# A change to a kernel

A Trainium2 kernel in raw Bass. Each change is traced through the code before it is run; then its result is given, and at the end why.

## The inputs

The reference program's inputs, by name, type and shape:

~~~text
x: float32 [4, 96, 64, 64]
L0_conv_ln_g: float32 [2, 96]
L0_conv_ln_b: float32 [2, 96]
L0_conv_in_w: float32 [2, 96, 384]
L0_conv_conv_w: float32 [2, 192, 4]
L0_conv_conv_b: float32 [2, 192]
L0_conv_xproj_w: float32 [2, 192, 38]
L0_conv_dt_w: float32 [2, 6, 192]
L0_conv_dt_b: float32 [2, 192]
L0_conv_A_log: float32 [2, 192, 16]
L0_conv_Dp: float32 [2, 192]
L0_conv_out_w: float32 [2, 192, 96]
L0_conv_gp_w: float32 [96, 96]
L0_conv_gp_b: float32 [96]
L0_conv_fus_w: float32 [96, 192]
L0_conv_fus_b: float32 [96]
L0_conv_bn_g: float32 [96]
L0_conv_bn_b: float32 [96]
L1_conv_in_w_a: float32 [192, 96]
L1_conv_conv_w_a: float32 [96, 1, 3, 3]
L1_conv_conv_b_a: float32 [96]
L1_conv_xproj_w_a: float32 [4, 22, 96]
L1_conv_dt_w_a: float32 [4, 96, 6]
L1_conv_dt_b_a: float32 [4, 96]
L1_conv_A_logs_a: float32 [384, 8]
L1_conv_Ds_a: float32 [384]
L1_conv_ln_g_a: float32 [96]
L1_conv_ln_b_a: float32 [96]
L1_conv_out_w_a: float32 [96, 96]
L1_conv_in_w_b: float32 [192, 96]
L1_conv_conv_w_b: float32 [96, 1, 3, 3]
L1_conv_conv_b_b: float32 [96]
L1_conv_xproj_w_b: float32 [4, 22, 96]
L1_conv_dt_w_b: float32 [4, 96, 6]
L1_conv_dt_b_b: float32 [4, 96]
L1_conv_A_logs_b: float32 [384, 8]
L1_conv_Ds_b: float32 [384]
L1_conv_ln_g_b: float32 [96]
L1_conv_ln_b_b: float32 [96]
L1_conv_out_w_b: float32 [96, 96]
L2_attn_w1: float32 [192, 96]
L2_attn_bn1_gamma: float32 [192]
L2_attn_bn1_beta: float32 [192]
L2_attn_bn1_mean: float32 [192]
L2_attn_bn1_var: float32 [192]
L2_attn_r: float32 [192, 192]
L2_attn_i: float32 [192, 192]
L2_attn_rb: float32 [192]
L2_attn_ib: float32 [192]
L2_attn_w2: float32 [96, 192]
L2_attn_bn2_gamma: float32 [96]
L2_attn_bn2_beta: float32 [96]
L2_attn_bn2_mean: float32 [96]
L2_attn_bn2_var: float32 [96]
L2_ffn_W1: float32 [384, 96]
L2_ffn_b1: float32 [384]
L2_ffn_W2: float32 [96, 384]
L2_ffn_b2: float32 [96]
L3_attn_Wqkv: float32 [96, 288]
L3_attn_bqkv: float32 [288]
L3_attn_Wff: float32 [96, 96]
L3_attn_bff: float32 [96]
L3_ffn_W1: float32 [384, 96]
L3_ffn_b1: float32 [384]
L3_ffn_W2: float32 [96, 384]
L3_ffn_b2: float32 [96]
~~~

## The kernel

This version passes the check below. Parts that the changes do not touch are left out, as marked.

~~~python
from contextlib import ExitStack
import numpy as np
import concourse.bass as bass
from concourse import mybir
F32 = mybir.dt.float32
BF16 = mybir.dt.bfloat16
F16 = mybir.dt.float16
F8 = mybir.dt.float8e5
ALU = mybir.AluOpType
ACT = mybir.ActivationFunctionType
C = 96
B = 4
HW = 64
L = HW * HW
T = 512
UNITS = B * L // T
EXP_LN = "natural_log_exp_and_others"
def wait(eng, semaphore, value):
    if isinstance(value, int) and value <= 0:
        return
    eng.wait_ge(semaphore, value)
class Phase:
    def __init__(self, nc, ctx, name):
        self.nc, self.ctx, self.name = nc, ctx, name
    def sb(self, name, shape, dt=F32):
        return self.ctx.enter_context(self.nc.sbuf_tensor(f"{self.name}_{name}", shape, dt))
    def ps(self, name, shape=(128, T), dt=F32):
# ... lines 28 to 34 stand in the diff
    HB = C // 32
    BLOCKS = 2 * HB
    G = BLOCKS * QUADS
    HG = G // 2
    RING_P = 16
    LAG = 2
    RING_H = 8
# ... lines 42 to 70 stand in the diff
        xres = p.sb("xres", [C, 2, T])
        xm = p.sb("xm", [C, T])
        sq = p.sb("sq", [C, T])
# ... lines 74 to 80 stand in the diff
        sp_ln = p.sb("sp_ln", [C, 2, T])
        sp_relu = p.sb("sp_relu", [C, 2, T])
        delta = p.sb("delta", [C, 2, T])
        du = p.sb("du", [C, 2, 2, T])
        delta_rep = p.sb("delta_rep", [128, 2, BLOCKS, T])
# ... lines 86 to 94 stand in the diff
        u_rep = [p.ps(f"u_rep{k}") for k in range(2)]
# ... lines 96 to 102 stand in the diff
        s_aexp, s_a = p.sem("aexp"), p.sem("a")
        s_xin = [p.sem("xin0"), p.sem("xin1")]
        s_xres = [p.sem("xres0"), p.sem("xres1")]
        s_mean, s_xm, s_sq, s_var = p.sem("mean"), p.sem("xm"), p.sem("sq"), p.sem("var")
        s_ln, s_rstd, s_xh, s_h, s_tail = p.sem("ln"), p.sem("rstd"), p.sem("xh"), p.sem("h"), p.sem("tail")
        s_before = p.sem("before")
        s_xz, s_raw, s_silu = p.sem("xz"), p.sem("raw"), p.sem("silu")
# ... lines 110 to 112 left out
        s_bc, s_bc_out, s_bc_rep = p.sem("bc"), p.sem("bc_out"), p.sem("bc_rep")
        s_du = p.sem("du")
        s_delta = [p.sem("delta0"), p.sem("delta1")]
        s_delta_out, s_rep_d, s_rep_u, s_dA = (
            [p.sem("delta_out0"), p.sem("delta_out1")], [p.sem("rep_d0"), p.sem("rep_d1")], p.sem("rep_u"), p.sem("dA"))
        s_dbx, s_scan, s_prod, s_carry, s_red = (p.sem("dbx"), p.sem("scan"), p.sem("prod"),
                                                 p.sem("carry"), p.sem("red"))
        s_diag = p.sem("diag")
# ... lines 121 to 151 stand in the diff
            def spread_bc(v, landed):
                sp.wait_ge(s_bc_out, landed)
                by_state = bc_rows[v].rearrange("(a n) t -> n a t", n=NB)
                for k in range(NB):
                    sp.dma_start(BC_rep[32 * k:32 * k + 32, v], by_state[k].unsqueeze(0).broadcast_to([32, 2 * QUADS, T])
                                 ).then_inc(s_bc_rep, 16)
            def store_delta(v, half, done):
                sp.wait_ge(s_delta[half], done)
                sp.dma_start(delta_rows[v, half], delta[:, half]).then_inc(s_delta_out[half], 16)
            def spread_delta(v, half, landed):
                sp.wait_ge(s_delta_out[half], landed)
                by_block = delta_rows[v, half].rearrange("(b c) t -> c b t", c=32)
                for k in range(NB):
                    sp.dma_start(delta_rep[32 * k:32 * k + 32, v, HB * half:HB * half + HB], by_block
                                 ).then_inc(s_rep_d[half], 16)
            def spread(v, done, landed):
                store_delta(v, 0, done)
                store_bc(v, done)
                spread_delta(v, 0, landed)
# ... lines 171 to 208 stand in the diff
            def mean(m, v):
                pe.wait_ge(s_xin[v], 16 * (m // 2 + 1) if isinstance(m, int) else 8 * (m - v) + 16)
                wait(pe, s_raw, 4 * m)
                nc.tensor.matmul(pre[0][0:C], centre_w[:], xin[:, v], start=True, stop=True).then_inc(s_mean, 1)
            def var(m, v):
# ... lines 214 to 257 stand in the diff
                    last = nc.tensor.matmul(y[32 * c:32 * c + 32], gather[:],
# ... lines 259 to 345 stand in the diff
            def silus(m, v):
                act.wait_ge(s_raw, 4 * m + 4)
# ... lines 348 to 359 stand in the diff
                nc.scalar.activation(sp_ln[:, half], sp_ln[:, half], ACT.Exp, scale=-1.0).then_inc(s_spe, 1)
                act.wait_ge(s_spe, 2 * m + half + 1)
                nc.scalar.activation(sp_ln[:, half], sp_ln[:, half], ACT.Ln, bias=1.0).then_inc(s_sp, 1)
# ... lines 363 to 367 left out
            def square(m):
# ... lines 369 to 371 left out
                nc.scalar.activation(xm[:], pre[0][0:C], ACT.Copy).then_inc(s_xm, 1)
                nc.scalar.activation(sq[:], pre[0][0:C], ACT.Square).then_inc(s_sq, 1)
            def evict_y(n, half):
                act.wait_ge(s_red, 2 * QUADS * n + QUADS * (half + 1))
                wait(act, s_out, n)
                nc.scalar.activation(ysk[:, half], y[:], ACT.Copy).then_inc(s_ysk, 1)
            def evict_out(n):
# ... lines 379 to 449 stand in the diff
                b, i = divmod(g, QUADS)
                dve.wait_ge(s_rep_u, BLOCKS * n + b + 1)
# ... lines 452 to 458 stand in the diff
                    elif has_next:
                        times_b(n + 1, 1 - u, 0)
                    dve.wait_ge(s_dA, G * n + s + 1)
# ... lines 462 to 468 stand in the diff
            times_b(0, 0, 0)
            bodies(dve, body)
        @block.gpsimd
        def _(pool):
            pool.wait_ge(s_set, 3)
# ... lines 474 to 478 left out
            def add_softplus(m, v, half):
                pool.wait_ge(s_sp, 2 * m + half + 1)
                wait(pool, s_delta_out[half], 16 * m)
                pool.tensor_tensor(delta[:, half], sp_relu[:, half], sp_ln[:, half], ALU.add).then_inc(s_delta[half], 1)
            def input_times_delta(m, v):
                pool.wait_ge(s_delta[0], m + 1)
                pool.wait_ge(s_delta[1], m + 1)
                wait(pool, s_rep_u, BLOCKS * (m - 1))
                pool.tensor_tensor(du[:, v], delta[:], xc[:, v], ALU.mult).then_inc(s_du, 1)
# ... lines 488 to 494 stand in the diff
                    wait(pool, s_red, 2 * QUADS * (n + (s - RING_P) // G) + QUADS * (before // HG) + before % QUADS + 1)
                    if s == 0:
# ... lines 497 to 503 stand in the diff
                    if has_ahead:
                        ahead_step(s, n + 2)
                    if has_next:
                        next_step(s, n + 1, 1 - u)
            def ahead_step(s, m):
                if s == 6:
                    normalise(m)
            def next_step(s, m, v):
                if s == 9:
                    add_softplus(m, v, 0)
                elif s == 11:
                    add_softplus(m, v, 1)
                elif s == 12:
                    input_times_delta(m, v)
            for s in range(G):
                ahead_step(s, 0)
            for s in range(G):
# ... lines 521 to 527 stand in the diff
    with nc.cleanup_on_exit(), ExitStack() as ctx:
        p = Phase(nc, ctx, name)
# ... lines 530 to 540 left out
        bias = p.sb("bias", [C, B])
# ... lines 542 to 544 left out
        scale = p.sb("scale", [C, 1])
# ... lines 546 to 560 left out
        s_w, s_x0, s_m, s_eps = p.sem("w"), [p.sem(f"x0{b}") for b in range(B)], [p.sem(f"m{b}") for b in range(B)], p.sem("eps")
        s_total, s_gp_ps, s_gp, s_b_ps, s_bias = (p.sem("total"), p.sem("gp_ps"), p.sem("gp"), p.sem("b_ps"),
                                                  p.sem("bias"))
        s_mm, s_ob, s_st, s_bn, s_ln, s_rs, s_scale, s_shift = (
            p.sem("mm"), p.sem("ob"), p.sem("st"), p.sem("bn"), p.sem("ln"), p.sem("rs"), p.sem("scale"),
# ... lines 566 to 569 left out
        s_norm, s_frame, s_out, s_zero = p.sem("norm"), p.sem("frame"), p.sem("out"), p.sem("zero")
# ... lines 571 to 680 left out
def ss2d_phase(nc, name, frames_io, x_out, proj_rows, weights, residual):
    N = 8
    D = 4
    NB = 4
    BLOCKS = C // 32
    G = 2 * BLOCKS
    GC = D * G
    R = 6
# ... lines 689 to 691 left out
    ROWS = T // HW
    P2 = HW + 2
    RING_H = 6
    RING_P = 12
    ACC = 5
    RING_A = 4
    with nc.cleanup_on_exit(), ExitStack() as ctx:
        p = Phase(nc, ctx, name)
        w_in, taps, cols, dt_b, ds_k, skip, w_proj, w_out, a_neg = (
            [p.sb(f"{what}{lay}", shape) for lay in range(2)]
            for what, shape in (("w_in", [C, 2 * C]), ("taps", [C, 9, C]), ("cols", [C, 3]), ("dt_b", [C, D]),
                                ("ds_k", [C, D]), ("skip", [C, 1]), ("w_proj", [C, D, C + 2 * N]),
                                ("w_out", [C, C]), ("a_neg", [128, GC])))
        sel = p.sb("sel", [C, BLOCKS, 128])
        gather = p.sb("gather", [128, 32])
        ident = p.sb("ident", [C, C])
# ... lines 708 to 712 left out
        xo = p.sb("xo", [C, ROWS, P2])
        xres = xo[:].rearrange("c y x -> c (y x)")[:, 0:T]
        xc = p.sb("xc", [C, 2 * L])
        Y = p.sb("Y", [C, 2 * L])
        sp_ln = p.sb("sp_ln", [C, T])
        dbc = p.sb("dbc", [C + 2 * N, 2, T])
        du = p.sb("du", [C, D, T])
        delta_rep = p.sb("delta_rep", [128, D, BLOCKS, T])
        BC_rep = p.sb("BC_rep", [128, D, 4, T])
        hs = p.sb("hs", [128, RING_H, T])
        x_dt, w_dt = ([hs[0:R, 2 * lay + v, 0:D * C].rearrange("r (k c) -> r k c", c=C) for lay in range(2)]
                      for v in range(2))
        prod = p.sb("prod", [128, RING_P, T])
        dA = p.sb("dA", [128, 4, T])
        zraw = p.sb("zraw", [C, T])
        carry = p.sb("carry", [128, (CH + 1) * GC])
# ... lines 729 to 733 left out
        pre = [p.ps(f"pre{k}") for k in range(2)]
        s_w1, s_wconv1 = p.sem("w1"), p.sem("wconv1")
        s_w, s_set, s_wconv, s_wd_ps, s_wd, s_aexp, s_a = (
            p.sem("w"), p.sem("set"), p.sem("wconv"), p.sem("wd_ps"), p.sem("wd"), p.sem("aexp"), p.sem("a"))
# ... lines 738 to 740 left out
        s_bc, s_out_rows, s_bc_rep = p.sem("bc"), p.sem("out_rows"), p.sem("bc_rep")
        s_relu, s_zr = p.sem("relu"), p.sem("zr")
        s_rep_d, s_rep_u, s_dA, s_dbx, s_scan, s_prod, s_carry, s_red = (
            p.sem("rep_d"), p.sem("rep_u"), p.sem("dA"), p.sem("dbx"), p.sem("scan"), p.sem("prod"),
            p.sem("carry"), p.sem("red"))
# ... lines 746 to 749 left out
        s_zin, s_z, s_sz, s_yg, s_xres, s_out, s_xo, s_store = (
            p.sem("zin"), p.sem("z"), p.sem("sz"), p.sem("yg"), p.sem("xres"), p.sem("out"), p.sem("xo"),
            p.sem("store"))
# ... lines 753 to 772 left out
        NW1 = 10
        s_diag = p.sem("diag")
        PRE = 3
# ... lines 776 to 800 left out
            def load_weights(lay, done, shared):
                w = weights[lay]
                for dst, src in ((w_in[lay], "in_w"), (taps[lay], "taps"), (cols[lay], "cols"), (dt_b[lay], "dt_b"),
                                 (ds_k[lay], "ds"), (x_dt[lay], "x_dt"), (w_dt[lay], "w_dt"), (w_out[lay], "w_out"),
                                 (a_neg[lay], "a_log")) + shared:
                    sp.dma_start(dst[:], w[src]).then_inc(done, 16)
                sp.dma_start(w_proj[lay][:, :, C:C + 2 * N], w["bc"]).then_inc(done, 16)
# ... lines 808 to 911 left out
            def delta_weights(lay):
                for k in range(D):
                    wait(pe, s_wd, D * lay + k)
                    nc.tensor.matmul(y[:, 0:C], x_dt[lay][:, k], w_dt[lay][:, k], start=True, stop=True
                                     ).then_inc(s_wd_ps, 1)
# ... lines 917 to 921 left out
            def convolve(lay, first, end, v=0, bank=pre[1]):
                for t in range(first, end):
                    dy, dx = divmod(t, 3)
                    last = nc.tensor.matmul(split(bank[0:C]), taps[lay][:, t], slabs[v][:, dy:dy + ROWS, dx:dx + HW],
                                            start=(t == 0), stop=(t == 8))
                if end == 9:
                    last.then_inc(s_conv, 1)
            def project(lay, k, image, r, all_rows):
                if k:
                    pe.wait_ge(s_xc, all_rows)
                nc.tensor.matmul(split(pre[0][0:C + 2 * N]), w_proj[lay][:, k], by_direction(xc, image, r, k),
                                 start=True, stop=True).then_inc(s_dd, 1)
# ... lines 934 to 941 left out
            def project_z(f, lay):
                pe.wait_ge(s_zin, 16 * (f + 1))
                nc.tensor.matmul(split(pre[1][0:C]), w_in[lay][:, C:2 * C], zin[:, :, 1:HW + 1], start=True, stop=True
                                 ).then_inc(s_z, 1)
            def project_out(f, lay):
                pe.wait_ge(s_yg, f + 1)
                if lay == 1:
                    pe.wait_ge(s_xres, 16 * (f - NA + 1))
                    nc.tensor.matmul(pre[1][0:C], ident[:], xres, start=True, stop=False)
                nc.tensor.matmul(pre[1][0:C], w_out[lay][:], xm[:], start=lay == 0, stop=True).then_inc(s_out, 1)
# ... lines 952 to 1088 left out
            def softplus_begin(lay, j, k):
                act.wait_ge(s_dd, j + 1)
                wait(act, s_delta, j)
                nc.scalar.activation(sp_ln[:], pre[0][0:C], ACT.Abs, bias=dt_b[lay][:, k:k + 1]).then_inc(s_spa, 1)
                wait(act, s_out_rows, 16 * (j - 1))
                wait(act, s_du, j - 1)
                nc.scalar.activation(dbc[0:C, k % 2], pre[0][0:C], ACT.Relu, bias=dt_b[lay][:, k:k + 1]).then_inc(s_relu, 1)
# ... lines 1096 to 1110 left out
            def evict_out(f, lay):
                act.wait_ge(s_out, f + 1)
                wait(act, s_store, 16 * f)
                if lay == 0:
                    nc.scalar.activation(xo[:, :, 1:HW + 1], split(pre[1][0:C]), ACT.Copy).then_inc(s_xo, 1)
                else:
                    nc.scalar.activation(xres, pre[1][0:C], ACT.Copy).then_inc(s_xo, 1)
# ... lines 1118 to 1122 left out
            def affine(f, lay):
                act.wait_ge(s_xh, f + 1)
                nc.scalar.activation(xm[:], xm[:], ACT.Identity, bias=cols[lay][:, 2:3], scale=cols[lay][:, 1:2]
                                     ).then_inc(s_yn, 1)
# ... lines 1127 to 1233 left out
            def conv_weights(lay, done):
                nc.vector.reduce_sum(skip[lay][:], ds_k[lay][:], axis=mybir.AxisListType.X)
                for t in range(9):
                    last = nc.vector.tensor_tensor(taps[lay][:, t], w_in[lay][:, 0:C], taps[lay][:, t], ALU.mult)
                last.then_inc(done, 1)
# ... lines 1239 to 1331 left out
            def gate(f):
                pool.wait_ge(s_yn, f + 1)
                pool.wait_ge(s_sz, f + 1)
                pool.tensor_tensor(xm[:], xm[:], zraw[:], ALU.mult).then_inc(s_yg, 1)
# ... lines 1336 to 1371 left out
RING = 4
def skewed(eng, parts):
    def at(t, u):
        for lag, step in parts:
            if not isinstance(t, int) or 0 <= t - lag < UNITS:
                step(t - lag, (u - lag) % RING)
# ... lines 1378 to 1386 left out
class TokenNorm:
    RING = 6
# ... lines 1389 to 1399 left out
        self.s_set = p.sem("lnset")
# ... lines 1401 to 1405 left out
    def later_loads(self, sp, source, first, end=B):
# ... lines 1407 to 1472 left out
def ffn_phase(nc, name, x_in, x_out, w):
    HID = 4 * C
# ... lines 1475 to 1486 left out
        w1 = p.sb("w1", [C, HID])
# ... lines 1488 to 1511 left out
        s_w, s_wq, s_bq, s_set = p.sem("w"), p.sem("wq"), p.sem("bq"), p.sem("set")
# ... lines 1513 to 1516 left out
        s_h8, s_out, s_o16, s_y16, s_res, s_store = (
            p.sem("h8set"), p.sem("out"), p.sem("o16"), p.sem("y16set"), p.sem("res"), p.sem("store"))
# ... lines 1519 to 1652 left out
        s_w, s_ones, s_zero, s_bff = p.sem("w"), p.sem("ones"), p.sem("zero"), p.sem("bff")
# ... lines 1654 to 1656 left out
        s_o, s_res, s_store = p.sem("o"), p.sem("res"), p.sem("store")
# ... lines 1658 to 1777 left out
        self.first = [p.ps(f"first{k}") for k in range(2)]
        self.second = [p.ps(f"second{k}") for k in range(2)]
        self.s_first, self.s_mid = p.sem("first"), p.sem("mid")
        self.s_second, self.s_res = p.sem("second"), p.sem("res")
        self.s_store = [p.sem(f"store{k}") for k in range(2)]
# ... lines 1783 to 1837 left out
        w1 = p.sb("w1", [C + 1, HID2])
# ... lines 1839 to 1844 left out
        scale = p.sb("scale", [C + 1, HID2])
# ... lines 1846 to 1851 left out
        s_w, s_eps, s_ones = p.sem("w"), p.sem("epsset"), p.sem("ones")
# ... lines 1853 to 1926 left out
def fourier_mid_phase(nc, name, spectrum, scratch, w):
    RING = 3
# ... lines 1929 to 1934 left out
        src = p.sb("src", [128, RING, NC8, HID2])
# ... lines 1936 to 1938 left out
        first = [p.ps(f"first{k}") for k in range(4)]
        z_ps = [p.ps(f"z{k}") for k in range(2)]
        second = [p.ps(f"second{k}") for k in range(2)]
        s_w = p.sem("w")
        s_in = [p.sem(f"in{k}") for k in range(RING)]
        s_first, s_mid, s_zps, s_z, s_second, s_res = (p.sem("first"), p.sem("mid"), p.sem("zps"), p.sem("z"),
                                                       p.sem("second"), p.sem("res"))
        s_store = [p.sem(f"store{k}") for k in range(2)]
# ... lines 1947 to 1984 left out
            def project(c, a):
                n = 2 * c + a
                pe.wait_ge(s_mid, PAIRS * c + 2 * a + 2)
                wait(pe, s_z, n - 1)
                for i in range(4):
                    for h in range(2):
                        last = nc.tensor.matmul(z_ps[a][:, i * C:(i + 1) * C], mid[:, c % 2, 2 * a + i // 2, i % 2, h],
                                                w2[:, h], start=(h == 0), stop=(h == 1))
                last.then_inc(s_zps, 1)
# ... lines 1994 to 2039 left out
def fourier_out_phase(nc, name, x_in, x_out, spectrum, w):
    RING = 4
    with nc.cleanup_on_exit(), ExitStack() as ctx:
# ... lines 2043 to 2045 left out
        src = p.sb("src", [128, RING, NC8, C])
# ... lines 2047 to 2050 left out
        scale = p.sb("scale", [C, 1])
# ... lines 2052 to 2055 left out
        s_w, s_eps, s_ln, s_rs, s_scale, s_drop, s_shift = (
# ... lines 2057 to 2060 left out
        s_y_ps, s_o, s_res, s_out = p.sem("yps"), p.sem("oset"), p.sem("res"), p.sem("out")
        block = ctx.enter_context(nc.Block())
        @block.sync
        def _(sp):
            def load(c):
# ... lines 2066 to 2087 left out
        def _(pe):
            pe.wait_ge(s_w, 32)
            for c in range(CHUNKS):
                pe.wait_ge(s_in[c % RING], 16 * (c // RING + 1))
                wait(pe, s_o, c - 3)
                for i in range(NC8):
                    last = nc.tensor.matmul(y_ps[c % 4][0:C, i * HW:(i + 1) * HW], src[:, c % RING, i],
# ... lines 2095 to 2128 left out
def conv_attn_hybrid(nc, x_units, x_images, out, w):
    def scratch(name, *shape):
        return nc.dram_tensor(name, shape, F32, kind="Internal").ap()
    seq = [scratch(f"seq{i}", C, UNITS, T) for i in range(2)]
# ... lines 2133 to 2135 left out
    bc_units = scratch("bc_units", 2, 32, T)
    delta_units = scratch("delta_units", 2, 2, C, T)
# ... lines 2138 to 2145 stand in the diff
    fourier_mid_phase(nc, "fmid", by_n2, by_k1, w["fourier"])
    fourier_out_phase(nc, "fout", lambda b: tokens[0][:, b], lambda b: tokens[1][:, b], by_k1, w["fourier"])
# ... lines 2148 to 2150 left out
def _blocks():
    sel = np.zeros((C, C // 32, 128), np.float32)
    gather = np.zeros((128, 32), np.float32)
# ... lines 2154 to 2158 left out
def _layout(inputs):
# ... lines 2160 to 2162 left out
    for i in range(2):
        q = {k[len("L0_conv_"):]: v[i] for k, v in inputs.items() if k.startswith("L0_conv_") and v.shape[0] == 2}
        xp = q["xproj_w"]
        sel, gather = _blocks()
# ... lines 2167 to 2179 left out
    for s in "ab":
        q = {k[len("L1_conv_"):-2]: v for k, v in inputs.items() if k.startswith("L1_conv_") and k.endswith("_" + s)}
        xp = q["xproj_w"]
        sel, gather = _blocks()
# ... lines 2184 to 2215 left out
def kernel(**inputs):
# ... lines 2217 to 2226 left out
    x_units, x_images = dram("x_units", units), dram("x_images", images)
    weights = {phase: {k: dram(f"in_{phase}_{k}", a) for k, a in w.items()} for phase, w in phases.items()}
# ... lines 2229 to 2232 left out
~~~

## The check

Each version is built for the chip and then run in the instruction-level simulator with its race detector on. The run must end, and the outputs must be finite and agree with the reference within bounds. A version can fail by a data race, a semaphore race, a deadlock, NaN or inf, wrong values, a read of memory that it has not written, or a refusal by the build. The simulator fills memory that was never written with NaN and refuses most reads of bytes that still belong to an earlier tile.

## Change 1, to the kernel above

~~~diff
--- before.py
+++ after.py
@@ -28,7 +28,7 @@
         return self.ctx.enter_context(self.nc.psum_tensor(f"{self.name}_{name}", list(shape), dt))
     def sem(self, name):
         return self.nc.alloc_semaphore(f"{self.name}_{name}")
-def mamba_phase(nc, name, x_in, x_out, bc_rows, delta_rows, w):
+def mamba_phase(nc, name, x_layers, bc_rows, delta_rows, weights):
     N = 16
     NB = 4
     QUADS = N // NB
@@ -42,29 +42,20 @@
     RING_A = 6
     R = 6
     K = 4
+    NU = 2 * UNITS
+    SLOTS = 2 * B
     with nc.cleanup_on_exit(), ExitStack() as ctx:
         p = Phase(nc, ctx, name)
-        w_in = p.sb("w_in", [C, 4 * C])
-        taps = p.sb("taps", [C, K, 2 * C])
-        w_conv = p.sb("w_conv", [C, K, 2 * C])
-        conv_b = p.sb("conv_b", [C, 2])
-        dt_b = p.sb("dt_b", [C, 2])
-        skip = p.sb("skip", [C, 2])
-        ln_g = p.sb("ln_g", [C, 1])
-        ln_b = p.sb("ln_b", [C, 1])
-        w_bc = p.sb("w_bc", [C, 2, 2 * N])
-        x_dt = p.sb("x_dt", [R, 2 * C])
-        w_dt = p.sb("w_dt", [R, 2 * C])
-        w_proj = p.sb("w_proj", [C, 2, 2 * C + 2 * N])
-        w_out = p.sb("w_out", [C, 2, C])
-        a_log = p.sb("a_log", [128, G])
-        a_exp = p.sb("a_exp", [128, G])
-        a_neg = p.sb("a_neg", [128, G])
+        w_in, w_conv, conv_b, dt_b, skip, ln_g, ln_b, w_proj, w_out, a_neg, skip_w = (
+            [p.sb(f"{what}{lay}", shape) for lay in range(2)]
+            for what, shape in (("w_in", [C, 4 * C]), ("w_conv", [C, K, 2 * C]), ("conv_b", [C, 2]), ("dt_b", [C, 2]),
+                                ("skip", [C, 2]), ("ln_g", [C, 1]), ("ln_b", [C, 1]),
+                                ("w_proj", [C, 2, 2 * C + 2 * N]), ("w_out", [C, 2, C]), ("a_neg", [128, G]),
+                                ("skip_w", [C, 2, C])))
         sel = p.sb("sel", [C, HB, 128])
         gather = p.sb("gather", [128, 32])
         ident = p.sb("ident", [C, C])
         centre_w = p.sb("centre_w", [C, C])
-        skip_w = p.sb("skip_w", [C, 2, C])
         mean_w = p.sb("mean_w", [C, C])
         eps = p.sb("eps", [C, 1])
         xin = p.sb("xin", [C, 2, T])
@@ -74,7 +65,7 @@
         rstd = p.sb("rstd", [C, T])
         xh = p.sb("xh", [C, T])
         h = p.sb("h", [C, K - 1 + T])
-        tails = p.sb("tails", [C, UNITS + B, K - 1])
+        tails = p.sb("tails", [C, 2 * (UNITS + B), K - 1])
         raw = p.sb("raw", [C, 4, T])
         xz = p.sb("xz", [C, 2, 4, T])
         xc, sz = xz[:, :, 0:2], xz[:, :, 2:4]
@@ -86,9 +77,10 @@
         bc = p.sb("bc", [2 * N, T])
         BC_rep = p.sb("BC_rep", [128, 2, 2 * QUADS, T])
         hs = p.sb("hs", [128, RING_H, T])
+        x_dt, w_dt = ([hs[0:R, 2 * lay + v, 0:2 * C] for lay in range(2)] for v in range(2))
         prod = p.sb("prod", [128, RING_P, T])
         dA = p.sb("dA", [128, RING_A, T])
-        carry = p.sb("carry", [128, (UNITS + B) * G])
+        carry = p.sb("carry", [128, (SLOTS + 1) * G])
         ysk = p.sb("ysk", [C, 2, T])
         xo = p.sb("xo", [C, T])
         out_ps = p.ps("out_ps", (C, T))
@@ -96,7 +88,8 @@
         dbx = [p.ps(f"dbx{k}") for k in range(2)]
         y = p.ps("y", (C, T))
         pre = [p.ps(f"pre{k}") for k in range(2)]
-        s_w = p.sem("w")
+        s_w, s_w1, s_wconv1 = p.sem("w"), p.sem("w1"), p.sem("wconv1")
+        s_zeroed = p.sem("zeroed")
         s_set = p.sem("set")
         s_wconv = p.sem("wconv")
         s_wd_ps, s_wd = p.sem("wd_ps"), p.sem("wd")
@@ -121,31 +114,36 @@
         s_ysk, s_yg, s_out, s_xo, s_store = (p.sem("ysk"), p.sem("yg"), p.sem("out"), p.sem("xo"),
                                              p.sem("store"))
         NW = 15
+        NW1 = 12
         def dbx_bank(g):
             b, i = divmod(g, QUADS)
             return (u_rep if i == QUADS - 1 else dbx)[(b if i == QUADS - 1 else b + i) % 2]
         def bodies(eng, body):
-            body(0, 0, True, True)
-            body(1, 1, True, True)
-            with eng.Fori(1, UNITS // 2 - 2) as i:
-                body(2 * i, 0, True, True)
-                body(2 * i + 1, 1, True, True)
-            for n in range(UNITS - 4, UNITS):
-                body(n, n % 2, n + 1 < UNITS, n + 2 < UNITS)
+            def at(n):
+                body(n, n % 2, [m // UNITS if 0 <= m < NU else None for m in (n - 1, n, n + 1, n + 2, n + 3)])
+            for n in range(2):
+                at(n)
+            for first, end, lay in ((2, UNITS - 4, 0), (UNITS + 2, NU - 4, 1)):
+                with eng.Fori(first // 2, end // 2) as i:
+                    body(2 * i, 0, [lay] * 5)
+                    body(2 * i + 1, 1, [lay] * 5)
+                for n in range(end, min(end + 6, NU)):
+                    at(n)
         block = ctx.enter_context(nc.Block())
         @block.sync
         def _(sp):
-            for dst, src in (
-                (w_in[:], w["in_w"]), (taps[:], w["taps"]),
-            ):
-                sp.dma_start(dst, src).then_inc(s_w, 16)
-            for dst, src in ((conv_b, "conv_b"), (dt_b, "dt_b"), (skip, "skip"), (ln_g, "ln_g"), (ln_b, "ln_b"),
-                             (x_dt, "x_dt"), (w_dt, "w_dt"), (w_out, "w_out"), (a_log, "a_log"),
-                             (sel, "sel"), (gather, "gather"), (ident, "ident"),
-                             (w_bc, "bc")):
-                sp.dma_start(dst[:], w[src]).then_inc(s_w, 16)
-            sp.dma_start(xin[:, 0], x_in[:, 0]).then_inc(s_xin[0], 16)
-            sp.dma_start(xin[:, 1], x_in[:, 1]).then_inc(s_xin[1], 16)
+            def load_weights(lay, done, shared):
+                w = weights[lay]
+                for dst, src in ((w_in[lay], "in_w"), (w_conv[lay], "taps"), (conv_b[lay], "conv_b"), (dt_b[lay], "dt_b"),
+                                 (skip[lay], "skip"), (ln_g[lay], "ln_g"), (ln_b[lay], "ln_b"), (x_dt[lay], "x_dt"),
+                                 (w_dt[lay], "w_dt"), (w_out[lay], "w_out"), (a_neg[lay], "a_log")) + shared:
+                    sp.dma_start(dst[:], w[src]).then_inc(done, 16)
+                sp.dma_start(w_proj[lay][:, :, 2 * C:2 * C + 2 * N], w["bc"]).then_inc(done, 16)
+            load_weights(0, s_w, ((sel, "sel"), (gather, "gather"), (ident, "ident")))
+            x_first = x_layers[0]
+            sp.dma_start(xin[:, 0], x_first[:, 0]).then_inc(s_xin[0], 16)
+            sp.dma_start(xin[:, 1], x_first[:, 1]).then_inc(s_xin[1], 16)
+            load_weights(1, s_w1, ())
             def store_bc(v, done):
                 sp.wait_ge(s_bc, done)
                 sp.dma_start(bc_rows[v], bc[:]).then_inc(s_bc_out, 16)
@@ -171,38 +169,43 @@
                 spread_bc(v, landed)
                 store_delta(v, 1, done)
                 spread_delta(v, 1, landed)
-            def body(n, u, has_next, has_ahead):
-                load, last, read, done, landed = (sp.snap(v) for v in (n + 3, n - 1, n + 2, n + 2, 16 * n + 32))
-                now = sp.snap(n)
-                if not (isinstance(n, int) and n + 3 >= UNITS):
+            def body(n, u, lays):
+                prev, lay, nxt, _, after = lays
+                read, done, landed, now = (sp.snap(v) for v in (n + 2, n + 2, 16 * n + 32, n))
+                own, = (sp.snap(v) for v in (n - UNITS * lay,))
+                if after is not None:
+                    load = sp.snap(n + 3 - UNITS * after)
                     wait(sp, s_mean, read)
-                    sp.dma_start(xin[:, 1 - u], x_in[:, bass.ds(load, 1)].rearrange("c a t -> c (a t)")
+                    sp.dma_start(xin[:, 1 - u], x_layers[after][:, bass.ds(load, 1)].rearrange("c a t -> c (a t)")
                                  ).then_inc(s_xin[1 - u], 16)
-                wait(sp, s_out, last)
-                sp.dma_start(xres[:, u], x_in[:, bass.ds(now, 1)].rearrange("c a t -> c (a t)")
+                if prev is not None:
+                    sp.wait_ge(s_out, now)
+                sp.dma_start(xres[:, u], x_layers[lay][:, bass.ds(own, 1)].rearrange("c a t -> c (a t)")
                              ).then_inc(s_xres[u], 16)
-                if not (isinstance(n, int) and n == 0):
+                if prev is not None:
+                    last = sp.snap(n - 1 - UNITS * prev)
                     wait(sp, s_xo, now)
-                    sp.dma_start(x_out[:, bass.ds(last, 1)].rearrange("c a t -> c (a t)"), xo[:]
+                    sp.dma_start(x_layers[prev + 1][:, bass.ds(last, 1)].rearrange("c a t -> c (a t)"), xo[:]
                                  ).then_inc(s_store, 16)
-                if has_next:
+                if nxt is not None:
                     spread(1 - u, done, landed)
             sp.wait_ge(s_mean, 1)
-            sp.dma_start(xin[:, 0], x_in[:, 2]).then_inc(s_xin[0], 16)
+            sp.dma_start(xin[:, 0], x_first[:, 2]).then_inc(s_xin[0], 16)
             spread(0, 1, 16)
             bodies(sp, body)
-            sp.wait_ge(s_xo, UNITS)
-            sp.dma_start(x_out[:, UNITS - 1], xo[:]).then_inc(s_store, 16)
-            sp.wait_ge(s_store, 16 * UNITS)
+            sp.wait_ge(s_xo, NU)
+            sp.dma_start(x_layers[2][:, UNITS - 1], xo[:]).then_inc(s_store, 16)
+            sp.wait_ge(s_store, 16 * NU)
         @block.tensor
         def _(pe):
             pe.wait_ge(s_w, 16 * NW)
-            for half in range(2):
-                if half:
-                    pe.wait_ge(s_wd, 1)
-                nc.tensor.matmul(y[:, 0:2 * C], x_dt[:, half * C:half * C + C], w_dt[:],
-                                 start=True, stop=True).then_inc(s_wd_ps, 1)
-            pe.wait_ge(s_set, 4)
+            def delta_weights(lay):
+                for half in range(2):
+                    wait(pe, s_wd, 2 * lay + half)
+                    nc.tensor.matmul(y[:, 0:2 * C], x_dt[lay][:, half * C:half * C + C], w_dt[lay],
+                                     start=True, stop=True).then_inc(s_wd_ps, 1)
+            delta_weights(0)
+            pe.wait_ge(s_set, 3)
             pe.wait_ge(s_diag, 3)
             pe.wait_ge(s_wconv, 1)
             pe.wait_ge(s_wd, 2)
@@ -214,44 +217,44 @@
                 pe.wait_ge(s_sq, m + 1)
                 pe.wait_ge(s_xm, m + 1)
                 nc.tensor.matmul(pre[0][0:C], mean_w[:], sq[:], start=True, stop=True).then_inc(s_var, 1)
-            def convolve(m, j, k):
+            def convolve(lay, m, j, k):
                 if k == 0:
                     pe.wait_ge(s_h, m + 1)
                     pe.wait_ge(s_before, m + 1)
                     wait(pe, (s_relu, s_bc)[j], (2 * m - 1, m)[j])
-                mm = nc.tensor.matmul(pre[1 - j][0:C], w_conv[:, k, j * C:j * C + C], h[:, k:k + T],
+                mm = nc.tensor.matmul(pre[1 - j][0:C], w_conv[lay][:, k, j * C:j * C + C], h[:, k:k + T],
                                       start=(k == 0), stop=(k == K - 1))
                 if k == K - 1:
                     mm.then_inc(s_xz, 1)
-            def project_z(m, j):
+            def project_z(lay, m, j):
                 pe.wait_ge(s_raw, 4 * m + j + 1)
-                nc.tensor.matmul(pre[1 - j][0:C], w_in[:, (2 + j) * C:(3 + j) * C], h[:, K - 1:K - 1 + T],
+                nc.tensor.matmul(pre[1 - j][0:C], w_in[lay][:, (2 + j) * C:(3 + j) * C], h[:, K - 1:K - 1 + T],
                                  start=True, stop=True).then_inc(s_xz, 1)
-            def project(m, v, half, has_ahead=False):
+            def project(lay, m, v, half, has_ahead=False):
                 pe.wait_ge(s_silu, m + 1)
                 if half and has_ahead:
                     pe.wait_ge(s_ln, m + 2)
                 at, wide = (C, C + 2 * N) if half else (0, C)
                 for kh in range(2):
-                    last = nc.tensor.matmul(pre[1 - half][0:wide], w_proj[:, kh, at:at + wide],
+                    last = nc.tensor.matmul(pre[1 - half][0:wide], w_proj[lay][:, kh, at:at + wide],
                                             xc[:, v, kh], start=(kh == 0), stop=(kh == 1))
                 last.then_inc(s_dd, 1)
-            def project_out(n, u, kh):
+            def project_out(lay, n, u, kh):
                 if kh == 0:
                     wait(pe, s_xo, n)
                     pe.wait_ge(s_xres[u], 16 * (n // 2 + 1) if isinstance(n, int) else 8 * (n - u) + 16)
                     nc.tensor.matmul(out_ps[:], ident[:], xres[:, u], start=True, stop=False)
                 pe.wait_ge(s_yg, 2 * n + kh + 1)
-                mm = nc.tensor.matmul(out_ps[:], w_out[:, kh], ysk[:, kh], start=False, stop=(kh == 1))
+                mm = nc.tensor.matmul(out_ps[:], w_out[lay][:, kh], ysk[:, kh], start=False, stop=(kh == 1))
                 if kh == 1:
                     mm.then_inc(s_out, 1)
             def rep_input(v, b):
                 nc.tensor.matmul(u_rep[b % 2][:], sel[:, b % HB], du[:, v, b // HB], start=True, stop=True
                                  ).then_inc(s_rep_u, 1)
-            def sum_quad(n, u, half, i):
+            def sum_quad(lay, n, u, half, i):
                 if i == 0:
                     wait(pe, s_ysk, 2 * n + half)
-                    nc.tensor.matmul(y[:], skip_w[:, half], xc[:, u, half], start=True, stop=False)
+                    nc.tensor.matmul(y[:], skip_w[lay][:, half], xc[:, u, half], start=True, stop=False)
                 g = HG * half + QUADS * (HB - 1) + i
                 pe.wait_ge(s_prod, G * n + g + 1)
                 for c in range(HB):
@@ -259,87 +262,97 @@
                                             prod[:, (G * u + HG * half + QUADS * c + i) % RING_P],
                                             start=False, stop=(i == QUADS - 1))
                 last.then_inc(s_red, 1)
-            def next_step(s, m, v, has_ahead):
+            def next_step(s, lay, m, v, has_ahead):
                 if s == 7:
-                    project(m, v, 0)
-                    project(m, v, 1, has_ahead)
-            def ahead_step(s, m, v):
+                    project(lay, m, v, 0)
+                    project(lay, m, v, 1, has_ahead)
+            def ahead_step(s, lay, m, v):
                 if s == 2:
                     mean(m, v)
                 elif s == 5:
                     var(m, v)
                 elif 14 <= s < 22:
-                    convolve(m, (s - 14) // K, (s - 14) % K)
+                    convolve(lay, m, (s - 14) // K, (s - 14) % K)
                 elif s >= 22:
-                    project_z(m, s - 22)
-            def body(n, u, has_next, has_ahead):
+                    project_z(lay, m, s - 22)
+            def body(n, u, lays):
+                prev, lay, nxt, ahead, _ = lays
+                has_next, has_ahead = nxt is not None, ahead is not None
                 for s in range(G):
                     b = s // QUADS
                     if has_next:
-                        next_step(s, n + 1, 1 - u, has_ahead)
+                        next_step(s, nxt, n + 1, 1 - u, has_ahead)
                     if s % QUADS == QUADS - 1 and (b + 2 < BLOCKS or has_next):
                         if b + 2 == BLOCKS:
                             pe.wait_ge(s_du, n + 2)
                         pe.wait_ge(s_scan, G * n + s + 1)
                         rep_input(u if b + 2 < BLOCKS else 1 - u, (b + 2) % BLOCKS)
                     if has_ahead:
-                        ahead_step(s, n + 2, u)
-                    if s == 6 and not (isinstance(n, int) and n == 0):
-                        project_out(n - 1, 1 - u, 0)
-                        project_out(n - 1, 1 - u, 1)
+                        ahead_step(s, ahead, n + 2, u)
+                    if s == 6 and prev is not None:
+                        project_out(prev, n - 1, 1 - u, 0)
+                        project_out(prev, n - 1, 1 - u, 1)
                     at = s - LAG - QUADS * (HB - 1)
                     if at >= 0 and at % HG < QUADS:
-                        sum_quad(n, u, at // HG, at % HG)
-                    elif at + G - HG < QUADS and not (isinstance(n, int) and n == 0):
-                        sum_quad(n - 1, 1 - u, 1, at + G - HG)
+                        sum_quad(lay, n, u, at // HG, at % HG)
+                    elif at + G - HG < QUADS and prev is not None:
+                        sum_quad(prev, n - 1, 1 - u, 1, at + G - HG)
             for s in range(G):
-                ahead_step(s, 0, 0)
+                ahead_step(s, 0, 0, 0)
             for s in range(G):
-                ahead_step(s, 1, 1)
-                next_step(s, 0, 0, True)
+                ahead_step(s, 0, 1, 1)
+                next_step(s, 0, 0, 0, True)
+            pe.wait_ge(s_w1, 16 * NW1)
+            delta_weights(1)
+            pe.wait_ge(s_wconv1, 1)
+            pe.wait_ge(s_wd, 4)
+            pe.wait_ge(s_diag, 5)
             pe.wait_ge(s_du, 1)
             for b in range(2):
                 rep_input(0, b)
             bodies(pe, body)
             for i in range(QUADS - LAG, QUADS):
-                sum_quad(UNITS - 1, 1, 1, i)
-            project_out(UNITS - 1, 1, 0)
-            project_out(UNITS - 1, 1, 1)
+                sum_quad(1, NU - 1, 1, 1, i)
+            project_out(1, NU - 1, 1, 0)
+            project_out(1, NU - 1, 1, 1)
         @block.scalar
         def _(act):
             act.wait_ge(s_w, 16 * NW)
             nc.scalar.preload_act_table_set(EXP_LN)
-            nc.scalar.activation(a_exp[:], a_log[:], ACT.Exp).then_inc(s_aexp, 1)
-            act.wait_ge(s_aexp, 1)
-            nc.scalar.mul(a_neg[:], a_exp[:], -1.0).then_inc(s_a, 1)
-            for half in range(2):
-                act.wait_ge(s_wd_ps, half + 1)
-                nc.scalar.activation(w_proj[:, half, 0:2 * C], y[:, 0:2 * C], ACT.Copy).then_inc(s_wd, 1)
+            def layer_weights(lay):
+                nc.scalar.activation(a_neg[lay][:], a_neg[lay][:], ACT.Exp).then_inc(s_aexp, 1)
+                act.wait_ge(s_aexp, lay + 1)
+                nc.scalar.mul(a_neg[lay][:], a_neg[lay][:], -1.0).then_inc(s_a, 1)
+                for half in range(2):
+                    nc.scalar.activation(skip_w[lay][:, half], ident[:], ACT.Copy, scale=skip[lay][:, half:half + 1]
+                                         ).then_inc(s_diag, 1)
+                for half in range(2):
+                    act.wait_ge(s_wd_ps, 2 * lay + half + 1)
+                    nc.scalar.activation(w_proj[lay][:, half, 0:2 * C], y[:, 0:2 * C], ACT.Copy).then_inc(s_wd, 1)
+                act.wait_ge(s_a, lay + 1)
+            layer_weights(0)
             act.wait_ge(s_set, 3)
-            act.wait_ge(s_a, 1)
-            for half in range(2):
-                nc.scalar.activation(skip_w[:, half], ident[:], ACT.Copy, scale=skip[:, half:half + 1]).then_inc(s_diag, 1)
             def rsqrt(m):
                 act.wait_ge(s_var, m + 1)
                 wait(act, s_xh, m)
                 nc.scalar.activation(rstd[:], pre[0][0:C], ACT.Ln, bias=eps[:]).then_inc(s_ln, 1)
                 act.wait_ge(s_ln, m + 1)
                 nc.scalar.activation(rstd[:], rstd[:], ACT.Exp, scale=-0.5).then_inc(s_rstd, 1)
-            def affine(m):
+            def affine(lay, m):
                 wait(act, s_xz, 4 * m)
                 wait(act, s_tail, m - B + 1)
-                nc.scalar.activation(h[:, 0:K - 1], tails[:, bass.ds(m, 1)].rearrange("c a k -> c (a k)"), ACT.Copy
+                nc.scalar.activation(h[:, 0:K - 1], tails[:, bass.ds(m + B * lay, 1)].rearrange("c a k -> c (a k)"), ACT.Copy
                                      ).then_inc(s_before, 1)
                 act.wait_ge(s_xh, m + 1)
-                nc.scalar.activation(h[:, K - 1:K - 1 + T], xh[:], ACT.Identity, bias=ln_b[:], scale=ln_g[:]
+                nc.scalar.activation(h[:, K - 1:K - 1 + T], xh[:], ACT.Identity, bias=ln_b[lay][:], scale=ln_g[lay][:]
                                      ).then_inc(s_h, 1)
-                nc.scalar.activation(tails[:, bass.ds(m + B, 1)].rearrange("c a k -> c (a k)"), xh[:, T - K + 1:T],
-                                     ACT.Identity, bias=ln_b[:], scale=ln_g[:]).then_inc(s_tail, 1)
-            def to_raw(m, j):
+                nc.scalar.activation(tails[:, bass.ds(m + B * lay + B, 1)].rearrange("c a k -> c (a k)"), xh[:, T - K + 1:T],
+                                     ACT.Identity, bias=ln_b[lay][:], scale=ln_g[lay][:]).then_inc(s_tail, 1)
+            def to_raw(lay, m, j):
                 act.wait_ge(s_xz, 4 * m + j + 1)
                 wait(act, s_silu, m)
                 if j < 2:
-                    nc.scalar.activation(raw[:, j], pre[1 - j][0:C], ACT.Identity, bias=conv_b[:, j:j + 1]
+                    nc.scalar.activation(raw[:, j], pre[1 - j][0:C], ACT.Identity, bias=conv_b[lay][:, j:j + 1]
                                          ).then_inc(s_raw, 1)
                 else:
                     nc.scalar.activation(raw[:, j], pre[3 - j][0:C], ACT.Copy).then_inc(s_raw, 1)
@@ -348,12 +361,12 @@
                 wait(act, s_yg, 2 * (m - 1))
                 nc.scalar.activation(xz[:, v], raw[:], ACT.Silu).then_inc(s_silu, 1)
                 nc.scalar.preload_act_table_set(EXP_LN)
-            def softplus_begin(m, half):
+            def softplus_begin(lay, m, half):
                 act.wait_ge(s_dd, 2 * m + half + 1)
                 wait(act, s_delta[half], m)
-                nc.scalar.activation(sp_ln[:, half], pre[1 - half][0:C], ACT.Abs, bias=dt_b[:, half:half + 1]
+                nc.scalar.activation(sp_ln[:, half], pre[1 - half][0:C], ACT.Abs, bias=dt_b[lay][:, half:half + 1]
                                      ).then_inc(s_spa, 1)
-                nc.scalar.activation(sp_relu[:, half], pre[1 - half][0:C], ACT.Relu, bias=dt_b[:, half:half + 1]
+                nc.scalar.activation(sp_relu[:, half], pre[1 - half][0:C], ACT.Relu, bias=dt_b[lay][:, half:half + 1]
                                      ).then_inc(s_relu, 1)
             def softplus_end(m, half):
                 act.wait_ge(s_spa, 2 * m + half + 1)
@@ -379,71 +392,84 @@
                 act.wait_ge(s_out, n + 1)
                 wait(act, s_store, 16 * n)
                 nc.scalar.activation(xo[:], out_ps[:], ACT.Copy).then_inc(s_xo, 1)
-            def next_step(s, m, v):
+            def next_step(s, lay, m, v):
                 if 2 <= s < 5 and not (s == 2 and isinstance(m, int) and m == 1):
-                    to_raw(m, s - 1)
+                    to_raw(lay, m, s - 1)
                 elif s == 10:
                     silus(m, v)
                 elif s == 13:
-                    softplus_begin(m, 0)
+                    softplus_begin(lay, m, 0)
                     softplus_end(m, 0)
                 elif s == 14:
-                    softplus_begin(m, 1)
+                    softplus_begin(lay, m, 1)
                     copy_bc(m)
                 elif s == 15:
                     softplus_end(m, 1)
-            def ahead_step(s, m):
+            def ahead_step(s, lay, m):
                 if s == 7:
                     square(m)
                 elif s == 9:
                     rsqrt(m)
                 elif s == 16:
-                    affine(m)
+                    affine(lay, m)
                 elif s == 22:
-                    to_raw(m, 0)
-            def body(n, u, has_next, has_ahead):
+                    to_raw(lay, m, 0)
+            def body(n, u, lays):
+                prev, lay, nxt, ahead, _ = lays
+                has_next, has_ahead = nxt is not None, ahead is not None
+                split = UNITS - B
+                last_of_layer = isinstance(n, int) and split <= n < UNITS
+                to, = (act.snap(v) for v in (SLOTS * G if last_of_layer else (n + B) % SLOTS * G,))
+                if prev is not None:
+                    last = isinstance(n, int) and split <= n - 1 < UNITS
+                    to_before, = (act.snap(v) for v in (SLOTS * G if last else (n - 1 + B) % SLOTS * G,))
                 for s in range(G):
                     if s in (0, HG):
                         act.wait_ge(s_rep_d[s // HG], 64 * n + 64)
                     wait(act, s_scan, G * n + s - RING_A + 1)
-                    nc.scalar.activation(dA[:, s % RING_A], delta_rep[:, u, s // QUADS], ACT.Exp, scale=a_neg[:, s:s + 1]
+                    nc.scalar.activation(dA[:, s % RING_A], delta_rep[:, u, s // QUADS], ACT.Exp, scale=a_neg[lay][:, s:s + 1]
                                          ).then_inc(s_dA, 1)
-                    if s >= RING_A or not (isinstance(n, int) and n == 0):
-                        at = G * (n + B) + s - RING_A
+                    if s >= RING_A or prev is not None:
+                        at = to + s - RING_A if s >= RING_A else to_before + G + s - RING_A
                         nc.scalar.activation(carry[:, bass.ds(at, 1)], hs[:, (s - RING_A) % RING_H, T - 1:T], ACT.Copy
                                              ).then_inc(s_carry, 1)
                     if has_ahead:
-                        ahead_step(s, n + 2)
+                        ahead_step(s, ahead, n + 2)
                     if has_next:
-                        next_step(s, n + 1, 1 - u)
-                    if s == 6 and not (isinstance(n, int) and n == 0):
+                        next_step(s, nxt, n + 1, 1 - u)
+                    if s == 6 and prev is not None:
                         evict_y(n - 1, 1)
                     if s == 19:
                         evict_y(n, 0)
-                    if s == 12 and not (isinstance(n, int) and n == 0):
+                    if s == 12 and prev is not None:
                         evict_out(n - 1)
             for s in range(G):
-                ahead_step(s, 0)
+                ahead_step(s, 0, 0)
             for s in range(G):
-                ahead_step(s, 1)
-                next_step(s, 0, 0)
-            to_raw(1, 1)
+                ahead_step(s, 0, 1)
+                next_step(s, 0, 0, 0)
+            to_raw(0, 1, 1)
+            act.wait_ge(s_w1, 16 * NW1)
+            layer_weights(1)
             bodies(act, body)
-            evict_y(UNITS - 1, 1)
-            evict_out(UNITS - 1)
+            evict_y(NU - 1, 1)
+            evict_out(NU - 1)
         @block.vector
         def _(dve):
             nc.vector.memset(mean_w[:], 1.0 / C).then_inc(s_set, 1)
             nc.vector.memset(eps[:], 1e-5).then_inc(s_set, 1)
-            nc.vector.memset(carry[:, 0:B * G], 0.0)
-            nc.vector.memset(tails[:, 0:B], 0.0).then_inc(s_set, 1)
+            nc.vector.memset(carry[:], 0.0)
+            nc.vector.memset(tails[:], 0.0).then_inc(s_set, 1)
             dve.wait_ge(s_set, 3)
             dve.wait_ge(s_w, 16 * NW)
-            nc.vector.tensor_copy(w_proj[:, :, 2 * C:2 * C + 2 * N], w_bc[:]).then_inc(s_set, 1)
             nc.vector.tensor_tensor(centre_w[:], ident[:], mean_w[:], ALU.subtract).then_inc(s_diag, 1)
-            for k in range(K):
-                last = nc.vector.tensor_tensor(w_conv[:, k], w_in[:, 0:2 * C], taps[:, k], ALU.mult)
-            last.then_inc(s_wconv, 1)
+            def conv_weights(lay, done):
+                for k in range(K):
+                    last = nc.vector.tensor_tensor(w_conv[lay][:, k], w_in[lay][:, 0:2 * C], w_conv[lay][:, k], ALU.mult)
+                last.then_inc(done, 1)
+            conv_weights(0, s_wconv)
+            dve.wait_ge(s_w1, 16 * NW1)
+            conv_weights(1, s_wconv1)
             def times_b(n, v, g):
                 if g == 0:
                     dve.wait_ge(s_bc_rep, 64 * n + 64)
@@ -452,7 +478,14 @@
                 if i < QUADS - 1:
                     wait(dve, s_scan, G * n + g - (2, 2, 1)[i])
                 nc.vector.tensor_tensor(dbx_bank(g)[:], u_rep[b % 2][:], BC_rep[:, v, i], ALU.mult).then_inc(s_dbx, 1)
-            def body(n, u, has_next, has_ahead):
+            def body(n, u, lays):
+                has_next = lays[2] is not None
+                at_first, = (dve.snap(v) for v in (n % SLOTS * G,))
+                if isinstance(n, int) and n == UNITS - B:
+                    dve.wait_ge(s_scan, G * n)
+                    nc.vector.memset(carry[:, UNITS % SLOTS * G:(UNITS % SLOTS + B) * G], 0.0).then_inc(s_zeroed, 1)
+                if isinstance(n, int) and n == UNITS:
+                    dve.wait_ge(s_zeroed, 1)
                 for s in range(G):
                     if s + 1 < G:
                         times_b(n, u, s + 1)
@@ -462,7 +495,7 @@
                     dve.wait_ge(s_dbx, G * n + s + 1)
                     wait(dve, s_prod, G * n + s - RING_H + 1)
                     wait(dve, s_carry, G * n + s - RING_H + 1)
-                    at = G * n + s
+                    at = at_first + s
                     nc.vector.tensor_tensor_scan(hs[:, s % RING_H], dA[:, s % RING_A],
                                                  dbx_bank(s)[:], carry[:, bass.ds(at, 1)], op0=ALU.mult, op1=ALU.add
                                                  ).then_inc(s_scan, 1)
@@ -488,7 +521,9 @@
             def gate(n, u, half):
                 pool.wait_ge(s_ysk, 2 * n + half + 1)
                 pool.tensor_tensor(ysk[:, half], ysk[:, half], sz[:, u, half], ALU.mult).then_inc(s_yg, 1)
-            def body(n, u, has_next, has_ahead):
+            def body(n, u, lays):
+                prev, _, nxt, ahead, _ = lays
+                has_next, has_ahead = nxt is not None, ahead is not None
                 for s in range(G):
                     pool.wait_ge(s_scan, G * n + s + 1)
                     before = (s - RING_P) % G
@@ -497,7 +532,7 @@
                         pool.wait_ge(s_bc_rep, 64 * n + 64)
                     pool.tensor_tensor(prod[:, (G * u + s) % RING_P], hs[:, s % RING_H], BC_rep[:, u, QUADS + s % QUADS],
                                        ALU.mult).then_inc(s_prod, 1)
-                    if s == 3 and not (isinstance(n, int) and n == 0):
+                    if s == 3 and prev is not None:
                         gate(n - 1, 1 - u, 1)
                     if s == 18:
                         gate(n, u, 0)
@@ -521,7 +556,7 @@
                 ahead_step(s, 1)
                 next_step(s, 0, 0)
             bodies(pool, body)
-            gate(UNITS - 1, 1, 1)
+            gate(NU - 1, 1, 1)
 def fusion_phase(nc, name, x_orig, mamba, x_res, x_norm, w):
     CH = L // T
     P2 = HW + 2
@@ -2138,8 +2173,7 @@
     tokens = [scratch(f"tokens{i}", C, B, L) for i in range(4)]
     by_n2 = scratch("by_n2", B, 2 * HW, HW, HID2)
     by_k1 = scratch("by_k1", B, 2 * HW, HW, C)
-    mamba_phase(nc, "mamba0", x_units, seq[0], bc_units, delta_units, w["mamba0"])
-    mamba_phase(nc, "mamba1", seq[0], seq[1], bc_units, delta_units, w["mamba1"])
+    mamba_phase(nc, "mamba", (x_units, *seq), bc_units, delta_units, (w["mamba0"], w["mamba1"]))
     fusion_phase(nc, "fusion", x_images, seq[1], hybrid, frames_io[:, 0:B], w["fusion"])
     ss2d_phase(nc, "scan", frames_io, tokens[0], proj_rows, (w["scan_a"], w["scan_b"]), hybrid)
     fourier_in_phase(nc, "fin", lambda b: tokens[0][:, b], by_n2, w["fourier"])
~~~

### Trace

1. Hunks in order.
 - Signature: `mamba_phase` takes `x_layers` and `weights`, and one call replaces two.
 - Weights: held in pairs per layer. `taps`, `w_bc`, `a_log` and `a_exp` go. `tails` gets 72 slots and `carry` gets 9.
 - `x_dt` and `w_dt` become views of `hs` slots 0..3.
 - Semaphores `s_w1`, `s_wconv1`, `s_zeroed` are new; `NW1 = 12`.
 - `bodies`: 64 units with a list `lays`.
 - Sync: `load_weights`, layer-indexed DRAM, a stronger `s_out` wait.
 - Tensor: layer arguments, `delta_weights(1)` before the bodies.
 - Scalar: `layer_weights`, slot arithmetic for `carry` and `tails`.
 - Vector: full memsets, `conv_weights`, a mid-run memset.
 - Pool: `lays`, and a final gate at 63.

2. Unit schedule. UNITS = 4*4096/512 = 32 and NU = 64. Units 0 and 1 are static, `Fori(1, 14)` gives 2..27, static 28..33, `Fori(17, 30)` gives 34..59, static 60..63. Every unit appears once. In the loops `[lay] * 5` is right: n = 27 looks to 30, n = 34 looks back to 33, n = 59 looks to 62. At n = 29 the list is 0,0,0,0,1, so the fifth entry is layer 1.

3. Does layer 1 read `seq[0]` before it lands? At n = 29, `load = n + 3 - UNITS * after` is 0. Store 0 was issued in body 1. Sync's `wait(sp, s_xo, now)` in body 28 needs `evict_out(27)`, which had `wait(act, s_store, 16 * n)` at 432. Only 27 stores had been issued by then, so 432 means every one landed. The chain trails the store by two units and the read trails by 28. For the last, n = 60 loads row 31, stored in body 32. `xres` at n = 32 reads row 0. Ordered by that `s_store` wait.

4. Store targets: n = 32 has prev 0 and last 31, giving `x_layers[1]`; n = 33 has prev 1 and last 0, giving `x_layers[2]`. The tail stores row 31 and waits for 1024. Rows and layers match.

5. The changed wait is `sp.wait_ge(s_out, now)`, formerly n-1. Could it hang? `project_out(n-1)` needs `xres[1-u]`, loaded in body n-1, and the same sync body later waits `s_xo` >= n, which already implies `s_out` >= n. `xres[u]` is needed only by `project_out(n)` in the next body. There is no cycle.

6. `carry`: G = 24. Unit n reads slot n%8 and writes (n+4)%8. Units 0..3 read zeros in slots 0..3; unit 4 reads slot 4, written by unit 0. Unit 4 overwrites slot 0 after `wait(act, s_scan, ...)`, which is past unit 0's scans. At n = 27 `to_before` is slot 6 (unit 26 writes 30%8), and the copies inside body 27 go to slot 7. Units 28..31 write slot 8, columns 192..215 of 216. In body 32 `to_before` is still slot 8 because n-1 = 31 is static.

7. Does the memset at n = 28 meet live data? It clears slots 0..3. Their last readers are units 24..27, covered by `dve.wait_ge(s_scan, G * n)` at 672. Their last writers are the copies of units 20..23, at most `s_carry` 576. The scan of unit 27, s = 23 waited for 664. Units 28..31 read 4..7 and write 8. Unit 32 reads slot 0 after `dve.wait_ge(s_zeroed, 1)`. These lines cover both sides.

8. Slot 8 is written by four successive units on the scalar engine. Scan j is issued after `s_carry` >= j-7, and the copy at s waits for scan 24n+s-6, hence for `s_carry` >= 24n+s-13. The earlier copy to that column is number 24(n-1)+s-5, well below. Ordered without relying on the queue.

9. `tails`: layer 0 unit m reads m and writes m+4, up to 35. Layer 1 unit 32 reads 36, zeroed, and writes 40; unit 63 writes 71 of 72. The full memset precedes the scalar engine's `act.wait_ge(s_set, 3)`. In range and initialised.

10. Views in `hs`: 192 columns fit in 512, and slots are 2*lay+v = 0..3. The first scan overwrites slot 0. The vector engine waited for `s_w` and `s_w1`, so both sets of DMA have landed. The tensor engine's `delta_weights(1)` reads finish before `pe.wait_ge(s_wd, 4)`, ahead of `rep_input`, whose `s_rep_u` gates `times_b` and so the scans. Closed by that chain.

11. Counts: layer 0 issues 11+3+1 = 15 DMAs, layer 1 11+1 = 12. `s_set` now gets 3 and the tensor wait fell from 4 to 3; `w_proj`'s last columns come by DMA under `s_w`. `s_diag` is 1+2, then 5. Could layer 1 increments meet the wait for 3? They follow `to_raw(0, 1, 1)`, which needs tensor work after that wait. No.

12. Startup cycle? Tensor reaches `s_w1` after `project_z(0, 1, 1)`, whose `s_raw` 6 comes from `to_raw(0, 1, 1)`, issued before `layer_weights(1)`. Then `s_wd_ps` 3, `s_wd` 3, 4, 4 alternate. The scalar wait there is for `s_wd_ps`, never for a body. Vector's `s_w1` wait depends only on DMAs issued before sync's first wait. `y` is free for `sum_quad` after `s_wd` 4. Progress is assured.

13. In-place `a_neg` Exp then mul has `act.wait_ge(s_aexp, lay + 1)`; `EXP_LN` is active after the last `silus` preload. `w_conv` is multiplied in place, same pattern, with `s_wconv1` awaited by the tensor engine.

14. Space, bytes per partition. Activations and rings: 190476 (of which `prod` 32768, `BC_rep` 32768, `delta_rep` 24576, `hs` and `xz` 16384 each). Paired weights: 2*8064 = 16128. `sel`, `gather` and three [C, C] matrices: 2816. `eps` 4, `tails` 864, `carry` 864. Total 211152. The Trainium skill's SBUF page gives 224 KiB less 16 KiB scratch, 212992. Rounding the small tensors to 32 bytes adds about 300. It fits by about 1.5 KB.

15. Remaining doubt: register expressions such as `n % SLOTS * G` inside `Fori` must lower; the printed lines do not show the builder's rule. The riskiest new access is the mid-run `carry` memset, closed by `dve.wait_ge(s_scan, G * n)` and the scans' `s_carry` waits. With no fault found, a pass is forecast.

Verdict before the run: it passes the check (chance of passing: 84 in 100).

### Result

The version passed the check. It also gave the right result on a Trainium2 chip.

## Why change 1 passed

A near version failed with a data race:

~~~text
RaceCondition: Single-core race (core 0)
WRITE(mamba_carry) without proper synchronization with prior op READ(mamba_carry) which is DVE instruction #1356, but this WRITE is only synchronized with DVE instructions through #1355.
[cut]
~~~

From that version to this one:

~~~diff
--- before.py
+++ after.py
@@ -90,4 +90,5 @@
         pre = [p.ps(f"pre{k}") for k in range(2)]
         s_w, s_w1, s_wconv1 = p.sem("w"), p.sem("w1"), p.sem("wconv1")
+        s_zeroed = p.sem("zeroed")
         s_set = p.sem("set")
         s_wconv = p.sem("wconv")
@@ -482,5 +483,8 @@
                 at_first, = (dve.snap(v) for v in (n % SLOTS * G,))
                 if isinstance(n, int) and n == UNITS - B:
-                    nc.vector.memset(carry[:, UNITS % SLOTS * G:(UNITS % SLOTS + B) * G], 0.0)
+                    dve.wait_ge(s_scan, G * n)
+                    nc.vector.memset(carry[:, UNITS % SLOTS * G:(UNITS % SLOTS + B) * G], 0.0).then_inc(s_zeroed, 1)
+                if isinstance(n, int) and n == UNITS:
+                    dve.wait_ge(s_zeroed, 1)
                 for s in range(G):
                     if s + 1 < G:
~~~

`carry` now holds nine slots instead of one per unit, so layer 1 must start from slots that layer 0 has used. At unit 28 the memset clears columns 0 to 95, slots 0 to 3. Units 24 to 27 read those slots, and the final scan of unit 27 reads column 95 immediately before the memset on the same engine.

`dve.wait_ge(s_scan, G * n)` keeps this right. It waits for 672, the count of every scan of units 0 to 27. The last writers were units 20 to 23, at most `s_carry` 576, and unit 27's last scan had waited for 664. Units 28 to 31 write slot 8, and unit 32 reads slot 0 only after `dve.wait_ge(s_zeroed, 1)`.

The near version had the bare memset. Its message reports a write of `mamba_carry` synchronized only through DVE instruction #1355 while a read was #1356. The lines that differ touch no other write of `carry`, so the write is this memset. Counting the printed VectorE instructions from one, #1355 is the `times_b` that unit 27's last `s_dbx` wait covers, and #1356 is that unit's scan at s = 22, the last but one; no wait covers either of its last two scans. The rule comes from the message: a VectorE write needs a wait or an explicit drain after an earlier read of the same bytes, even when that read is on VectorE too. The Trainium skill's VectorE page speaks of same-engine read-after-write, the order that `s_zeroed` gives, and not of this write after a read; it also says that one intervening VectorE instruction removes the stale read, and units 28 to 31 lie between. Removing `s_zeroed` alone: not run.

The trace in hindsight. The forecast was right. Step 7 decided it: it named the memset, set 672 against the readers in units 24 to 27, and cited both waits that the near version lacked. Recounted: 24*28 = 672, 24*24 = 576, 648+23-7 = 664, and the space total 211152 all hold. Step 14's rounding to 32 bytes and step 15's doubt about `n % SLOTS * G` in `Fori` rested on unprinted builder rules; the result settles that the kernel fits and that the expressions build.

To carry over. When a buffer is cut down to reused slots and cleared in mid-run, check that a wait or an explicit drain orders the clear after the last read, even when reader and writer share VectorE, and the next reader after the clear.
